# A change to a kernel

A Trainium2 kernel in raw Bass. Each change is traced through the code before it is run; then its result is given, and at the end why.

## The inputs

From the reference program:

~~~python
kernel_name = 'mk_conv_attn_hybrid_d2_conv_nchw256_r4_55dfe7'
~~~

The reference program's inputs, by name, type and shape:

~~~text
x: float32 [32, 64, 56, 56]
L0_conv_weight: float32 [64, 64, 3, 3]
L1_attn_W_q: float32 [64, 32]
L1_attn_W_k: float32 [64, 32]
L1_attn_W_v: float32 [64, 32]
L1_attn_W_o: float32 [32, 64]
L1_attn_b_o: float32 [64]
L1_ffn_Wr: float32 [64, 8]
L1_ffn_br: float32 [8]
L1_ffn_W1: float32 [8, 64, 64]
L1_ffn_b1: float32 [8, 64]
L1_ffn_g1: float32 [8, 64]
L1_ffn_be1: float32 [8, 64]
L1_ffn_m1: float32 [8, 64]
L1_ffn_v1: float32 [8, 64]
L1_ffn_W2: float32 [8, 64, 64]
L1_ffn_b2: float32 [8, 64]
L1_ffn_g2: float32 [8, 64]
L1_ffn_be2: float32 [8, 64]
L1_ffn_m2: float32 [8, 64]
L1_ffn_v2: float32 [8, 64]
L1_ffn_Wo: float32 [8, 64, 64]
L1_ffn_bo: float32 [8, 64]
~~~

## The kernel

This version passes the check below. Parts that the changes do not touch are left out, as marked.

~~~python
import numpy as np
import concourse.bass as bass
from concourse import mybir
from contextlib import ExitStack
F32, F32R = mybir.dt.float32, mybir.dt.float32r
ALU, ACT, AX = mybir.AluOpType, mybir.ActivationFunctionType, mybir.AxisListType
P = 128
C = 64
HW = 56
PAIRS = HW // 2
HALF = PAIRS * HW
S = 2 * HALF
U = 32
HID, EXP = 64, 8
EP = EXP // 2
CH = 4
CW = HALF // CH
CP = PAIRS // CH
QC = 8
QW = HALF // QC
KB = -(-S // P)
SP = KB * P
MC = 7
MW = S // MC
KS = 3 * U
MR = 4
NMR = -(-KB // MR)
AHEAD = 5
PADW = HW + 2
RB = -(-HALF // P)
RW = RB * P
# ... lines 32 to 35 left out
SPLIT = HALF // P
TURNS = [[(slice(0, P), 0, SPLIT), (slice(0, U), SPLIT, SPLIT + 1)],
         [(slice(U, 2 * U), SPLIT, SPLIT + 1), (slice(2 * U, P), SPLIT, SPLIT + 1),
          (slice(0, P), SPLIT + 1, KB - 1), (slice(0, 2 * U), KB - 1, KB)]]
GROUP = 3
ROUNDS = KB // GROUP
TURN = 1
VISIT = TURN * GROUP
BLOCKS = ROUNDS * GROUP
SLOT = QC * BLOCKS
VISITS = SLOT // VISIT
HELD, SUMS = 16, 8
THIRD = 2 * (-(-QW // GROUP))
DVE_LAG = 0
VALUE_AFTER = HELD - VISIT
VISIT_AT, DOOR = 0.0, 1
# ... lines 52 to 54 left out
PREPARE_AT = (0.4, 2.6, 5.3, 7.6, 19.2, 19.9, 25.4, 28.1, 30.6, 32.6, 35.9, 38.6)
# ... lines 56 to 62 left out
    at = n * VISIT + VISIT + VALUE_AFTER + VISIT_AT
# ... lines 64 to 104 left out
        at = PREPARE_AT[n]
# ... lines 106 to 112 left out
    for first, count, start, end, stage in ((0, ahead, BORDER, SLOT - LAST_MAX, "prepare"), (ahead, KB - ahead, 0.5, BORDER - 6, "attend")):
# ... lines 114 to 127 left out
    def __init__(self, slot, use, after, x_use, x_before):
        self.slot, self.use, self.after, self.x_use, self.x_before = slot, use, after, x_use, x_before
# ... lines 130 to 136 left out
    def __init__(self, c):
        self.c, self.parity = c, c % 2
    def count(self, per, n):
        return self.c * per + n
# ... lines 141 to 143 left out
def wait_apart(engine, semaphore, value, passed):
    wait(engine, semaphore, value)
    engine.sem_inc(passed, 1)
ACT_LAG = 0.9
def walk(engine, images, lag, step):
    order = timeline(lag)
    x_total = [0]
    def slot(normalize, prepare, attend, norms):
        stages = {"normalize": normalize, "prepare": prepare, "attend": attend, "norms": norms}
        uses, after, x_uses = {}, {}, {}
        for _, stage, kind, args in order:
# ... lines 155 to 161 left out
        at = attend if attend is not None else norms
        for _, stage, kind, args in order:
            if stages[stage] is not None:
                x_use = x_uses.get((stage, "project", args[:1]) if kind == "divide" else (stage, kind, args))
                place = Place(None if attend is None and norms is None else at, uses.get((kind, args)), after.get((kind, args)),
                              x_use, x_total[0])
                step(stage, kind, stages[stage], place, *args)
        x_total[0] += len(x_uses)
# ... lines 170 to 176 stand in the diff
    with ctx:
        def sb(name, shape, dt=F32):
            return ctx.enter_context(nc.sbuf_tensor(name, shape, dt))
        def sem(name):
            return ctx.enter_context(nc.semaphore(name))
        block, pair = sb("block", [P, P]), sb("pair", [P, P])
        eps5, turned_to = sb("eps5", [P, 1]), sb("turned_to", [P, 1])
        conv_st = sb("conv_st", [P, 4, 3, P], F32R)
        wq_st, wk_st = sb("wq_st", [P, 4, U]), sb("wk_st", [P, 4, U])
        wv_st = sb("wv_st", [P, 2, U])
# ... lines 187 to 193 stand in the diff
        gm, gsq, gvar, gln, gs, gb = (sb(n, [P, 1]) for n in ("gm", "gsq", "gvar", "gln", "gs", "gb"))
        tres, xn = sb("tres", [P, HALF]), sb("xn", [P, HALF])
        sq, rstd = sb("sq", [P, 2, CW]), sb("rstd", [P, 2, CW])
# ... lines 197 to 216 left out
        pb = [ctx.enter_context(nc.psum_tensor(f"bank{j}", [P, 512], F32)) for j in range(8)]
# ... lines 218 to 224 left out
        pad_hi, pad_lo = sem("pad_hi"), sem("pad_lo")
# ... lines 226 to 232 left out
        row_ready = [sem(f"row_ready{r}") for r in range(NMR)]
# ... lines 234 to 245 left out
        with nc.Block() as block1:
            @block1.sync
            def _(sp):
                def load(dst, src):
                    sp.dma_start(dst, src).then_inc(loaded_w, 16)
# ... lines 251 to 265 left out
                def step(stage, kind, im, place, *a):
                    n, par = im.c, im.parity
                    if kind == "fetch":
# ... lines 269 to 275 left out
                        for h in range(2):
                            sp.dma_start(xpk[h * C:(h + 1) * C, :].rearrange("c (r w) -> c r w", w=HW), x_rows[n, h]).then_inc(xpk_loaded, 16)
                    elif kind == "row":
                        r, = a
                        blocks = slice(r * MR, min((r + 1) * MR, KB))
                        n0, n1 = blocks.start * P, min(blocks.stop * P, S)
                        sp.wait_ge(rowmax_ready, im.count(NMR, r + 1))
                        sp.dma_start(row_dram[par, blocks, :].rearrange("b p -> p b"), row_max[:, par, blocks].bitcast(F32),
                                     allow_slow_non_contiguous=True).then_inc(row_bounced, 16)
                        sp.wait_ge(row_bounced, im.count(16 * NMR, 16 * r + 16))
                        sp.dma_start(qs[par][KS:KS + 1, n0:n1].bitcast(F32), row_dram[par:par + 1].rearrange("a b p -> a (b p)")[:, n0:n1]).then_inc(row_ready[r], 16)
                    elif kind == "store":
# ... lines 288 to 293 stand in the diff
                sp.wait_ge(x2_stored, 16 * images)
            @block1.gpsimd
            def _(gp):
# ... lines 297 to 352 left out
            def _(dve):
# ... lines 354 to 373 left out
                def step(stage, kind, im, place, *a):
# ... lines 375 to 405 left out
                    elif stage == "prepare":
# ... lines 407 to 416 left out
                        elif kind == "proj":
# ... lines 418 to 421 left out
                            if n < 2:
                                src = src.rearrange("p (c i) -> p c i", i=QW)
                            dve.wait_ge(part_hi, im.count(4 * CH, 4 * q + n + 1))
                            v.tensor_tensor(dst, src, dst.bitcast(F32), ALU.subtract).then_inc(m_used, 1)
                        elif kind == "values":
                            n, = a
                            dve.wait_ge(v_done, im.count(2, n + 1))
                            for rows, b0, b1 in TURNS[n]:
                                at = (b0 - n * SPLIT) * U
                                last = v.transpose(vs[par][rows, b0:b1, 0:U], xb[rows, at:at + (b1 - b0) * U].rearrange("p (b u) -> p b u", u=U))
# ... lines 432 to 437 stand in the diff
                    elif kind == "divide":
                        c, n = a
                        cols = slice(c * QW, (c + 1) * QW)
                        if n < 2:
                            half = slice(n * QW // 2, (n + 1) * QW // 2)
                            v.reciprocal(rden[:, half], xb[:, QW + half.start:QW + half.stop]).then_inc(divided, 1)
                            return
                        if n == 2:
                            dve.wait_ge(divided, im.count(3 * QC, 3 * c + 2))
                            v.tensor_tensor(xb[:, QW:2 * QW], xb[:, 0:QW], rden[:], ALU.mult).then_inc(divided, 1)
                        else:
                            dve.wait_ge(divided, im.count(3 * QC, 3 * c + 3))
# ... lines 450 to 459 left out
            def _(act):
# ... lines 461 to 463 left out
                def step(stage, kind, im, place, *a):
# ... lines 465 to 481 left out
                    elif stage == "prepare":
# ... lines 483 to 494 left out
                        elif kind == "proj":
                            q, n = a
                            src = m_bank[place.bank()][0:KS, 0:CW]
                            if n < 2:
                                src = src.rearrange("p (c i) -> p c i", i=QW)
                            act.wait_ge(m_done, place.m(place.use + 1))
                            s.activation(proj_cols((qs, ks)[n // 2][par], slice(0, KS), q, n), src, ACT.Copy).then_inc(part_hi, 1)
                    elif kind == "score":
                        c, k = a
                        n = c * KB + k
                        act.wait_ge(s_done, im.count(QC * KB, n + 1))
# ... lines 506 to 511 stand in the diff
                        q, = a
                        if kind == "mean":
                            act.wait_ge(x_used, place.x(place.x_use + 1))
                            s.activation(sq2[:, q % 2, :], piece(xn2, q), ACT.Square).then_inc(sq2_ready, 1)
                        elif kind == "var":
# ... lines 517 to 519 left out
                            s.activation(rstd2[:, q % 2, :], xb[:, 0:CW], ACT.Ln, bias=eps5[:]).then_inc(x_used, 1)
                            act.wait_ge(x_used, place.x(place.x_use + 1))
                            s.activation(rstd2[:, q % 2, :], rstd2[:, q % 2, :], ACT.Exp, scale=-0.5).then_inc(rstd2_ready, 1)
                walk(act, images, ACT_LAG, step)
            @block1.tensor
            def _(pe):
# ... lines 526 to 533 left out
                def step(stage, kind, im, place, *a):
# ... lines 535 to 613 left out
                    elif kind == "values":
# ... lines 615 to 618 left out
                        for j in range(4):
                            blocks = [b for b in range(KB) if n * HALF <= b * P + j * U < (n + 1) * HALF and b * P + j * U < S]
                            at = blocks[0] * P + j * U - n * HALF
                            to = (blocks[0] - n * SPLIT) * U
                            size = len(blocks)
                            moving = turn_view(at, size)
                            last = mm(xb[j * U:(j + 1) * U, to:to + size * U], wv_st[:, n, :], moving, start=True, stop=True)
                        last.then_inc(v_done, 1)
# ... lines 627 to 717 stand in the diff
                links = [0]
                def link(ins):
# ... lines 720 to 933 stand in the diff
def constants():
    n = np.arange(P)
# ... lines 936 to 944 stand in the diff
    nc = bacc.Bacc("TRN2", target_bir_lowering=False, num_devices=1)
    arrays, args = {}, []
    for name, a in [(n, inputs[n]) for n in INPUTS] + list(constants().items()):
        a = np.ascontiguousarray(a)
        arrays[f"in_{name}_dram"] = a
        args.append(nc.dram_tensor(f"in_{name}_dram", a.shape, F32, kind="ExternalInput").ap())
    shape = tuple(inputs["x"].shape)
    out = nc.dram_tensor("out_dram", shape, F32, kind="ExternalOutput").ap()
# ... lines 953 to 955 left out
~~~

## The check

Each version is built for the chip and then run in the instruction-level simulator with its race detector on. The run must end, and the outputs must be finite and agree with the reference within bounds. A version can fail by a data race, a semaphore race, a deadlock, NaN or inf, wrong values, a read of memory that it has not written, or a refusal by the build. The simulator fills memory that was never written with NaN and refuses most reads of bytes that still belong to an earlier tile.

## Change 1, to the kernel above

~~~diff
--- before.py
+++ after.py
@@ -170,7 +170,7 @@
     stage_of = [Image(n) for n in range(images)]
     for n in range(images + 3):
         slot(*(stage_of[n - k] if 0 <= n - k < images else None for k in range(4)))
-def attention_phase(nc, images, x, conv_w, w_q, w_k, w_v, w_o, b_o, ident_in, block_in, pair_in, t2_dram, x2_dram, row_dram, ident, feat):
+def attention_phase(nc, images, x, conv_w, w_q, w_k, w_v, w_o, b_o, ident_in, block_in, pair_in, t2_dram, x2_dram, row_dram, ident, feat, xin, experts):
     x_rows = x.rearrange("i c (r a) w -> i a c r w", a=2)
     x_flat = x.rearrange("i c h w -> i c (h w)")
     ctx = ExitStack()
@@ -187,7 +187,6 @@
         wo_st, den_st = sb("wo_st", [P, C]), sb("den_st", [P, C])
         ones = sb("ones", [P, U])
         bo_col = sb("bo_col", [P, 1])
-        xin = sb("xin", [P, S])
         xpk = sb("xpk", [P, HALF])
         pad = sb("pad", [P, HW + 2, PADW], F32R)
         stats, mv2 = sb("stats", [P, MC, 6]), sb("mv2", [P, 2])
@@ -288,6 +287,10 @@
                         sp.wait_ge(xn2_ready, im.count(CH, CH))
                         sp.dma_start(t2_dram[n].rearrange("a c n -> (a c) n"), t2[:, par, :]).then_inc(t2_stored[par], 16)
                         sp.dma_start(x2_dram[n].rearrange("a c n -> (a c) n"), xn2[:]).then_inc(x2_stored, 16)
+                        if n == images - 2:
+                            sp.wait_ge(pad_hi, images * CH)
+                            sp.wait_ge(pad_lo, images * CH)
+                            experts.load(sp)
                 walk(sp, images, 0.0, step)
                 for j in range(2):
                     sp.wait_ge(t2_stored[j], 16 * images // 2)
@@ -432,6 +435,10 @@
                             last.then_inc(x_used, 1)
                     elif kind == "project":
                         c, = a
+                        if c == QC - 3 and im.c == images - 1:
+                            experts.zero(dve)
+                        if c == QC - 1 and im.c == images - 1:
+                            experts.fold(dve)
                         dve.wait_ge(proj_done, im.count(QC, c + 1))
                         if c == 0 and im.c:
                             wait(dve, t2_stored[par], im.c // 2 * 16)
@@ -506,6 +513,8 @@
                         s.activation(probs[:, held(c, k), :], s_bank[n % 3][:, 0:2 * QW], ACT.Exp, scale=SCALE).then_inc(p_ready, 1)
                     elif kind == "gather":
                         c, = a
+                        if c == QC - 2 and im.c == images - 1:
+                            experts.roots(act)
                         act.wait_ge(o_done, im.count(QC, c + 1))
                         s.activation(osb[:, c % 2, :], o_bank[:, 0:2 * QW], ACT.Copy).then_inc(o_saved, 1)
                     elif stage == "norms" and kind in ("mean", "var"):
@@ -627,91 +636,203 @@
                 walk(pe, images, 0.0, step)
 def rows_of(w):
     return w.rearrange("(e a) h k -> a h e k", a=2)
-def expert_phase(nc, images, w_r, b_r, w1, b1, g1, be1, m1, v1, w2, b2, g2, be2, m2, v2, w3, b3, select_in,
-                 t2_dram, x2_dram, out, ident, feat):
+class Parameters:
+    def __init__(self, nc, sem, spare, w_r, b_r, w1, b1, g1, be1, m1, v1, w2, b2, g2, be2, m2, v2, w3, b3):
+        self.nc = nc
+        self.spare, self.used = spare, 0
+        self.w_r, self.b_r, self.w1, self.w2, self.w3, self.b3, self.g2, self.v2 = w_r, b_r, w1, w2, w3, b3, g2, v2
+        self.firsts = (("b1", b1), ("g1", g1), ("be1", be1), ("m1", m1), ("v1", v1))
+        self.seconds = (("b2", b2), ("g2", g2), ("be2", be2), ("m2", m2), ("v2", v2))
+        self.loaded, self.zeroed, self.logs_ready, self.powers_ready, self.chain, self.ready = (
+            sem(n) for n in ("par_loaded", "par_zeroed", "par_logs", "par_powers", "par_chain", "par_ready"))
+        self.w1f = self.carve(P, EXP * HID).rearrange("p (e h) -> p e h", e=EXP)
+        self.w2f = self.carve(P, EXP * HID).rearrange("p (e h) -> p e h", e=EXP)
+        self.w3f = self.carve(P, EP * C).rearrange("p (e h) -> p e h", e=EP)
+        self.g2row, self.s2row = self.carve(P, EXP * HID), self.carve(P, EXP * HID)
+        self.cols = {n: self.carve(P, 2 * EP) for n, _ in self.firsts}
+        self.cols.update({n: self.carve(P, EP) for n, _ in self.seconds})
+        self.tmp = {n: self.carve(P, 2 * EP if n[-1] == "1" else EP)
+                    for n in ("l1", "r1", "s1", "d1", "p1", "c1", "l2", "r2", "s2", "d2", "p2", "c2", "n2")}
+        self.c2_st = self.carve(P, EP * EXP).rearrange("p (e n) -> p e n", e=EP)
+        self.eps3 = self.carve(P, 1)
+        self.b3f = self.carve(EXP, C)
+        self.wr_sb, self.br_row = self.carve(P, EXP), self.carve(P, EXP)
+    def carve(self, rows, size):
+        at, self.used = self.used, self.used + size
+        return self.spare[0:rows, at:at + size]
+    LOADS = 16 * (2 * 19 + 4)
+    def load(self, sp):
+        def load(dst, src):
+            sp.dma_start(dst, src).then_inc(self.loaded, 16)
+        for h in range(2):
+            rows = slice(h * C, (h + 1) * C)
+            load(self.w1f[rows], self.w1.rearrange("e d h -> d e h"))
+            load(self.w2f[rows], self.w2.rearrange("e h k -> h e k"))
+            load(self.wr_sb[rows], self.w_r)
+            load(self.w3f[rows], rows_of(self.w3)[h])
+            for name, src in self.firsts + self.seconds:
+                sp.dma_start(self.cols[name][rows, 0:EP], src.rearrange("(e a) h -> a h e", a=2)[h], allow_slow_non_contiguous=True).then_inc(self.loaded, 16)
+            for name, src in self.firsts:
+                sp.dma_start(self.cols[name][rows, EP:2 * EP], src.rearrange("(e a) h -> a h e", a=2)[1 - h], allow_slow_non_contiguous=True).then_inc(self.loaded, 16)
+        load(self.b3f, self.b3)
+        load(self.br_row, self.b_r.partition_broadcast(P))
+        load(self.g2row, self.g2.rearrange("e k -> (e k)").partition_broadcast(P))
+        load(self.s2row, self.v2.rearrange("e k -> (e k)").partition_broadcast(P))
+    def roots(self, act):
+        s, tmp, cols = self.nc.scalar, self.tmp, self.cols
+        act.wait_ge(self.loaded, self.LOADS)
+        act.wait_ge(self.zeroed, 2)
+        s.activation(tmp["l1"], cols["v1"], ACT.Ln, bias=self.eps3)
+        s.activation(tmp["l2"], cols["v2"], ACT.Ln, bias=self.eps3)
+        s.activation(self.s2row, self.s2row, ACT.Ln, bias=self.eps3).then_inc(self.logs_ready, 1)
+        act.wait_ge(self.logs_ready, 1)
+        s.activation(tmp["r1"], tmp["l1"], ACT.Exp, scale=-0.5)
+        s.activation(tmp["r2"], tmp["l2"], ACT.Exp, scale=-0.5)
+        s.activation(self.s2row, self.s2row, ACT.Exp, scale=-0.5).then_inc(self.powers_ready, 1)
+    def zero(self, dve):
+        v = self.nc.vector
+        dve.wait_ge(self.loaded, self.LOADS)
+        v.memset(self.c2_st, 0.0).then_inc(self.zeroed, 1)
+        v.memset(self.eps3, 1e-3).then_inc(self.zeroed, 1)
+    def fold(self, dve):
+        v, tmp, cols = self.nc.vector, self.tmp, self.cols
+        links = [0]
+        def link(ins):
+            links[0] += 1
+            ins.then_inc(self.chain, 1)
+            dve.wait_ge(self.chain, links[0])
+        dve.wait_ge(self.zeroed, 2)
+        dve.wait_ge(self.powers_ready, 1)
+        for n in "12":
+            v.tensor_tensor(tmp["s" + n], cols["g" + n], tmp["r" + n], ALU.mult)
+            link(v.tensor_tensor(tmp["d" + n], cols["b" + n], cols["m" + n], ALU.subtract))
+            link(v.tensor_tensor(tmp["p" + n], tmp["d" + n], tmp["s" + n], ALU.mult))
+            link(v.tensor_tensor(tmp["c" + n], tmp["p" + n], cols["be" + n], ALU.add))
+        v.tensor_scalar(tmp["n2"], tmp["c2"], -1.0, None, ALU.mult)
+        link(v.tensor_tensor(self.s2row, self.s2row, self.g2row, ALU.mult))
+        v.tensor_tensor(self.w2f, self.w2f, self.s2row.rearrange("p (e m) -> p e m", e=EXP), ALU.mult)
+        for e in range(EXP):
+            rows = slice((e % 2) * HID, (e % 2 + 1) * HID)
+            last = v.tensor_copy(self.c2_st[rows, e // 2, e:e + 1], tmp["c2"][rows, e // 2:e // 2 + 1])
+        last.then_inc(self.ready, 1)
+class Unit:
+    def __init__(self, n, groups):
+        self.n = n
+        self.e, self.pair = n % EP, n // EP
+        self.p = self.pair % 2
+        self.piece, self.at = self.pair // (2 * groups), self.pair % (2 * groups) * 2
+        self.half, self.r = self.piece // CH, self.piece % CH
+def expert_phase(nc, images, par, t2_dram, x2_dram, gate_dram, out, ident, feat):
     out_rows = out.rearrange("i c (r a) w -> i a c r w", a=2)
     groups = images // 4
+    units = [Unit(n, groups) for n in range(2 * CH * groups * 2 * EP)]
+    pairs = units[::EP]
+    per_piece = len(pairs) // (2 * CH)
+    tmp = par.tmp
     ctx = ExitStack()
     with ctx:
         def sb(name, shape, dt=F32):
             return ctx.enter_context(nc.sbuf_tensor(name, shape, dt))
         def sem(name):
             return ctx.enter_context(nc.semaphore(name))
-        eps3 = sb("eps3", [P, 1])
-        select = sb("select", [EXP, EP, P])
-        w1f = sb("w1f", [P, EXP, HID])
-        w2f = sb("w2f", [P, EXP, HID])
-        w3f = sb("w3f", [P, EP, C])
-        g2row, v2row, r2row, s2row = (sb(n, [P, EXP * HID]) for n in ("g2row", "v2row", "r2row", "s2row"))
-        cols = {n: sb("col_" + n, [P, 2 * EP if n[-1] == "1" else EP]) for n in ("b1", "g1", "be1", "m1", "v1", "b2", "g2", "be2", "m2", "v2")}
-        tmp = {n: sb("tmp_" + n, [P, 2 * EP if n[-1] == "1" else EP])
-               for n in ("l1", "r1", "s1", "d1", "p1", "c1", "l2", "r2", "s2", "d2", "p2", "c2", "n2")}
-        c2_st = sb("c2_st", [P, EP, EXP])
-        b3f, b3w = sb("b3f", [EXP, C]), sb("b3w", [EXP, 2, C])
-        wr_sb, br_row = sb("wr_sb", [P, EXP]), sb("br_row", [P, EXP])
+        b3w = sb("b3w", [EXP, 2, C])
         NB = 2 * RB
         logits, shifted, powers, gates = (sb(n, [P, NB, EXP]) for n in ("logits", "shifted", "powers", "gates"))
         top, total, inverse = sb("top", [P, NB]), sb("total", [P, NB]), sb("inverse", [P, NB])
         gates_t = sb("gates_t", [EXP, 2 * RW])
-        gate_w = sb("gate_w", [P, EP, CW])
-        bias_w = sb("bias_w", [P, CW])
-        xs = sb("xs", [P, 4, CW])
+        gate_w = sb("gate_w", [P, 2, EP, CW])
+        bias_w = sb("bias_w", [P, 2 * CH, CW])
+        xs = sb("xs", [P, 2, 2, CW])
         res = sb("res", [P, 2, CW])
         h1, h2 = sb("h1", [P, 2, 2, CW]), sb("h2", [P, 2, 2, CW])
         fin = sb("fin", [P, 2, CW])
-        pb = [ctx.enter_context(nc.psum_tensor(f"ebank{j}", [P, 2, 512], F32)) for j in range(4)]
-        bank1, bank2, bank3, bank4 = pb
-        a_bank = (bank1, bank4)
-        loaded, filled, cols_ready, row_ready, chain, w_ready = (sem(n) for n in ("loaded2", "filled2", "cols_ready", "rows_ready2", "chain2", "w_ready2"))
-        c2_ready, b3_done, logits_done, shift_ready, powers_ready, gates_ready, turned, turn_saved = (
-            sem(n) for n in ("c2_ready", "b3_done", "logits_done", "shift_ready", "powers_ready", "gates_ready", "turned", "turn_saved"))
-        half_done = sem("half_done")
-        gate_done, gate_saved, gate_passed = sem("gate_done"), sem("gate_saved"), sem("gate_passed")
-        xs_loaded, res_loaded = ([sem(f"{n}{p}") for p in range(2)] for n in ("xs_loaded", "res_loaded"))
-        a_done, c_done, res_ready, fin_ready, stored = ([sem(f"{n}{p}") for p in range(2)] for n in ("a_done", "c_done", "res_ready", "fin_ready", "stored"))
-        tile_passed = sem("tile_passed")
-        a_half, h1_ready, b_done, h2_ready = (
-            sem(n) for n in ("a_half", "h1_ready", "b_done", "h2_ready"))
-        TURN_BANKS = -(-NB // 4)
+        l1_bank = [ctx.enter_context(nc.psum_tensor(f"l1_bank{j}", [P, 512], F32)) for j in range(3)]
+        l2_bank = ctx.enter_context(nc.psum_tensor("l2_bank", [P, 2, 512], F32))
+        even_bank = [ctx.enter_context(nc.psum_tensor(f"even_bank{j}", [P, 512], F32)) for j in range(2)]
+        odd_bank = ctx.enter_context(nc.psum_tensor("odd_bank", [P, 512], F32))
+        chain = sem("chain2")
+        b3_done, logits_done, shift_ready, powers_ready, gates_ready, turned, turn_saved = (
+            sem(n) for n in ("b3_done", "logits_done", "shift_ready", "powers_ready", "gates_ready", "turned", "turn_saved"))
+        b3_ready, gates_stored, bias_done, bias_saved = (sem(n) for n in ("b3_ready", "gates_stored", "bias_done", "bias_saved"))
+        xs_loaded, res_loaded, gates_loaded = ([sem(f"{n}{p}") for p in range(2)] for n in ("xs_loaded", "res_loaded", "gates_loaded"))
+        xs_used, l3_done, res_ready, odd_used, fin_ready, stored = (
+            [sem(f"{n}{p}") for p in range(2)] for n in ("xs_used", "l3_done", "res_ready", "odd_used", "fin_ready", "stored"))
+        l1_done, h1_ready, l2_done, h2_ready = (sem(n) for n in ("l1_done", "h1_ready", "l2_done", "h2_ready"))
+        def part(dram, q, j):
+            return dram[q.at + j, q.half, :, q.r * CW:(q.r + 1) * CW]
+        def load_pair(sp, q):
+            for j in range(2):
+                sp.dma_start(xs[0:C, q.p, j, :], part(x2_dram, q, j)).then_inc(xs_loaded[q.p], 16)
+                sp.dma_start(xs[C:P, q.p, j, :], part(x2_dram, q, j ^ 1)).then_inc(xs_loaded[q.p], 16)
+        def load_res(sp, q):
+            for h in range(2):
+                sp.dma_start(res[h * C:(h + 1) * C, q.p, :], part(t2_dram, q, h)).then_inc(res_loaded[q.p], 16)
+        def load_gates(sp, piece):
+            at = piece // CH * RW + piece % CH * CW
+            for a in range(2):
+                src = gate_dram.rearrange("(e a) n -> a e n", a=2)[a, :, at:at + CW]
+                sp.dma_start(gate_w[a * HID:(a + 1) * HID, piece % 2, :, :], src.partition_broadcast(HID)).then_inc(gates_loaded[piece % 2], 16)
+        TURNS = -(-NB // 4)
+        turn_bank = even_bank
+        def turn_cols(n):
+            return slice(4 * n * P, min(4 * n + 4, NB) * P)
+        def turns_for(piece):
+            return (piece // CH * RW + piece % CH * CW + CW - 1) // (4 * P) + 1
+        def store(gp, q):
+            gp.wait_ge(fin_ready[q.p], q.pair // 2 + 1)
+            for h in range(2):
+                dst = out_rows[q.at + h, q.half, :, q.r * CP:(q.r + 1) * CP, :]
+                gp.dma_start(dst, fin[h * C:(h + 1) * C, q.p, :].rearrange("c (r w) -> c r w", w=HW)).then_inc(stored[q.p], 16)
         with nc.Block() as block2:
             @block2.sync
             def _(sp):
-                def load(dst, src):
-                    sp.dma_start(dst, src).then_inc(loaded, 16)
-                load(select[:], select_in)
-                for h in range(2):
-                    load(w1f[h * C:(h + 1) * C, :, :], w1.rearrange("e d h -> d e h"))
-                    load(w2f[h * C:(h + 1) * C, :, :], w2.rearrange("e h k -> h e k"))
-                    load(wr_sb[h * C:(h + 1) * C, :], w_r)
-                    load(w3f[h * C:(h + 1) * C, :, :], rows_of(w3)[h])
-                    for name, src in (("b1", b1), ("g1", g1), ("be1", be1), ("m1", m1), ("v1", v1), ("b2", b2), ("g2", g2), ("be2", be2), ("m2", m2), ("v2", v2)):
-                        sp.dma_start(cols[name][h * C:(h + 1) * C, 0:EP], src.rearrange("(e a) h -> a h e", a=2)[h], allow_slow_non_contiguous=True).then_inc(loaded, 16)
-                    for name, src in (("b1", b1), ("g1", g1), ("be1", be1), ("m1", m1), ("v1", v1)):
-                        sp.dma_start(cols[name][h * C:(h + 1) * C, EP:2 * EP], src.rearrange("(e a) h -> a h e", a=2)[1 - h], allow_slow_non_contiguous=True).then_inc(loaded, 16)
-                load(b3f[:], b3)
-                load(br_row[:], b_r.partition_broadcast(P))
-                load(g2row[:], g2.rearrange("e k -> (e k)").partition_broadcast(P))
-                load(v2row[:], v2.rearrange("e k -> (e k)").partition_broadcast(P))
-            LOADS = 16 * (1 + 2 * 19 + 4)
+                for q in pairs[0:2]:
+                    load_pair(sp, q)
+                    load_res(sp, q)
+                for n in range(TURNS):
+                    sp.wait_ge(turn_saved, n + 1)
+                    sp.dma_start(gate_dram[:, turn_cols(n)], gates_t[:, turn_cols(n)]).then_inc(gates_stored, 16)
+                    for piece in range(2):
+                        if turns_for(piece) == n + 1:
+                            sp.wait_ge(gates_stored, 16 * n + 16)
+                            load_gates(sp, piece)
+                sp.wait_ge(gates_stored, 16 * TURNS)
+                for q in pairs[1:]:
+                    before = pairs[(q.n // EP) - 1]
+                    if q.n // EP >= 2:
+                        sp.wait_ge(xs_used[q.p], q.pair // 2)
+                        load_pair(sp, q)
+                    if q.pair % per_piece == 0 and q.piece + 1 < 2 * CH:
+                        sp.wait_ge(h2_ready, q.n)
+                        load_gates(sp, q.piece + 1)
+                    if q.n // EP >= 2:
+                        sp.wait_ge(fin_ready[q.p], q.pair // 2)
+                        load_res(sp, q)
             @block2.gpsimd
             def _(gp):
-                gp.memset(c2_st[:], 0.0).then_inc(filled, 1)
-                gp.memset(eps3[:], 1e-3).then_inc(filled, 1)
+                for q in pairs:
+                    gp.wait_ge(res_loaded[q.p], 32 * (q.pair // 2 + 1))
+                    gp.wait_ge(bias_saved, q.piece + 1)
+                    gp.tensor_tensor(res[:, q.p, :], res[:, q.p, :], bias_w[:, q.piece, :], ALU.add).then_inc(res_ready[q.p], 1)
+                    if q.pair:
+                        store(gp, pairs[q.pair - 1])
+                store(gp, pairs[-1])
+                for p in range(2):
+                    gp.wait_ge(stored[p], 32 * len(pairs) // 2)
             @block2.scalar
             def _(act):
                 s = nc.scalar
-                act.preload_act_table_set("natural_log_exp_and_others")
-                act.wait_ge(loaded, LOADS)
-                act.wait_ge(filled, 2)
-                s.activation(tmp["l1"][:], cols["v1"][:], ACT.Ln, bias=eps3[:])
-                s.activation(tmp["l2"][:], cols["v2"][:], ACT.Ln, bias=eps3[:])
-                s.activation(r2row[:], v2row[:], ACT.Ln, bias=eps3[:]).then_inc(row_ready, 1)
-                act.wait_ge(row_ready, 1)
-                s.activation(tmp["r1"][:], tmp["l1"][:], ACT.Exp, scale=-0.5)
-                s.activation(tmp["r2"][:], tmp["l2"][:], ACT.Exp, scale=-0.5)
-                s.activation(s2row[:], r2row[:], ACT.Exp, scale=-0.5).then_inc(row_ready, 1)
                 act.wait_ge(shift_ready, 1)
                 s.activation(powers[:], shifted[:], ACT.Exp).then_inc(powers_ready, 1)
+                for n in range(2 * CH):
+                    act.wait_ge(bias_done, n + 1)
+                    s.activation(bias_w[:, n, :], l1_bank[n % 3][:, 0:CW], ACT.Copy).then_inc(bias_saved, 1)
+                for u in units:
+                    act.wait_ge(l1_done, u.n + 1)
+                    for j in range(2):
+                        at = j * EP + u.e
+                        s.activation(h1[:, u.n % 2, j, :], l1_bank[(2 * u.n + j) % 3][:, 0:CW], ACT.Relu,
+                                     bias=tmp["c1"][:, at:at + 1], scale=tmp["s1"][:, at:at + 1]).then_inc(h1_ready, 1)
             @block2.vector
             def _(dve):
                 v = nc.vector
@@ -720,214 +841,130 @@
                     links[0] += 1
                     ins.then_inc(chain, 1)
                     dve.wait_ge(chain, links[0])
-                dve.wait_ge(loaded, LOADS)
-                dve.wait_ge(filled, 2)
-                dve.wait_ge(row_ready, 2)
-                for n in "12":
-                    v.tensor_tensor(tmp["s" + n][:], cols["g" + n][:], tmp["r" + n][:], ALU.mult)
-                    link(v.tensor_tensor(tmp["d" + n][:], cols["b" + n][:], cols["m" + n][:], ALU.subtract))
-                    link(v.tensor_tensor(tmp["p" + n][:], tmp["d" + n][:], tmp["s" + n][:], ALU.mult))
-                    link(v.tensor_tensor(tmp["c" + n][:], tmp["p" + n][:], cols["be" + n][:], ALU.add))
-                v.tensor_scalar(tmp["n2"][:], tmp["c2"][:], -1.0, None, ALU.mult)
-                link(v.tensor_tensor(s2row[:], s2row[:], g2row[:], ALU.mult))
-                v.tensor_tensor(w2f[:], w2f[:], s2row[:].rearrange("p (e m) -> p e m", e=EXP), ALU.mult)
-                for e in range(EXP):
-                    rows = slice((e % 2) * HID, (e % 2 + 1) * HID)
-                    last = v.tensor_copy(c2_st[rows, e // 2, e:e + 1], tmp["c2"][rows, e // 2:e // 2 + 1])
-                last.then_inc(c2_ready, 1)
                 dve.wait_ge(b3_done, 1)
-                v.tensor_tensor(b3w[:, 0, :], bank4[0:EXP, 0, 0:C], b3f[:], ALU.add)
-                v.tensor_tensor(b3w[:, 1, :], bank4[0:EXP, 0, 0:C], b3f[:], ALU.add)
+                v.tensor_tensor(b3w[:, 0, :], odd_bank[0:EXP, 0:C], par.b3f, ALU.add)
+                v.tensor_tensor(b3w[:, 1, :], odd_bank[0:EXP, 0:C], par.b3f, ALU.add).then_inc(b3_ready, 1)
                 dve.wait_ge(logits_done, 1)
-                link(v.scalar_tensor_tensor(logits[:], bank4[:, 1, 0:NB * EXP].rearrange("p (b e) -> p b e", e=EXP), 1.0 / images,
-                                            br_row[:].rearrange("p (b e) -> p b e", b=1).broadcast_to([P, NB, EXP]), ALU.mult, ALU.add))
+                for h in range(2):
+                    last = v.scalar_tensor_tensor(logits[:, h * RB:(h + 1) * RB, :], l2_bank[:, h, 0:RB * EXP].rearrange("p (b e) -> p b e", e=EXP), 1.0 / images,
+                                                  par.br_row.rearrange("p (b e) -> p b e", b=1).broadcast_to([P, RB, EXP]), ALU.mult, ALU.add)
+                link(last)
                 link(v.tensor_reduce(top[:], logits[:], AX.X, ALU.max))
                 v.tensor_tensor(shifted[:], logits[:], top[:].rearrange("p (b e) -> p b e", e=1).broadcast_to([P, NB, EXP]), ALU.subtract).then_inc(shift_ready, 1)
                 dve.wait_ge(powers_ready, 1)
                 link(v.tensor_reduce(total[:], powers[:], AX.X, ALU.add))
                 link(v.reciprocal(inverse[:], total[:]))
                 v.tensor_tensor(gates[:], powers[:], inverse[:].rearrange("p (b e) -> p b e", e=1).broadcast_to([P, NB, EXP]), ALU.mult).then_inc(gates_ready, 1)
-                for n in range(TURN_BANKS):
-                    b1_, b0_ = min(4 * n + 4, NB), 4 * n
+                for n in range(TURNS):
+                    cols = turn_cols(n)
                     dve.wait_ge(turned, n + 1)
-                    v.tensor_copy(gates_t[:, b0_ * P:b1_ * P], bank3[0:EXP, n % 2, 0:(b1_ - b0_) * P]).then_inc(turn_saved, 1)
+                    v.tensor_copy(gates_t[:, cols], turn_bank[n % 2][0:EXP, 0:cols.stop - cols.start]).then_inc(turn_saved, 1)
+                def first_half(q):
+                    dve.wait_ge(l3_done[q.p], q.pair // 2 + 1)
+                    dve.wait_ge(res_ready[q.p], q.pair // 2 + 1)
+                    v.tensor_tensor(res[:, q.p, :], odd_bank[:, 0:CW], res[:, q.p, :], ALU.add).then_inc(odd_used[q.p], 1)
+                def second_half(q):
+                    dve.wait_ge(odd_used[q.p], q.pair // 2 + 1)
+                    if q.pair >= 2:
+                        dve.wait_ge(stored[q.p], 32 * (q.pair // 2))
+                    v.tensor_tensor(fin[:, q.p, :], even_bank[q.p][:, 0:CW], res[:, q.p, :], ALU.add).then_inc(fin_ready[q.p], 1)
+                for u in units:
+                    if u.n % (EP * per_piece) == 0:
+                        dve.wait_ge(gates_loaded[u.piece % 2], 32 * (u.piece // 2 + 1))
+                    dve.wait_ge(l2_done, u.n + 1)
+                    v.scalar_tensor_tensor(h2[:, u.n % 2, :, :], l2_bank[:, :, 0:CW], tmp["n2"][:, u.e:u.e + 1],
+                                           gate_w[:, u.piece % 2, u.e:u.e + 1, :].broadcast_to([P, 2, CW]), ALU.max, ALU.mult).then_inc(h2_ready, 1)
+                    if u.pair and u.e == 0:
+                        first_half(pairs[u.pair - 1])
+                    if u.pair and u.e == 1:
+                        second_half(pairs[u.pair - 1])
+                first_half(pairs[-1])
+                second_half(pairs[-1])
             @block2.tensor
             def _(pe):
                 mm = nc.tensor.matmul
-                pe.wait_ge(c2_ready, 1)
+                pe.wait_ge(par.ready, 1)
                 for e in range(EP):
-                    last = mm(bank4[0:EXP, 0, 0:C], c2_st[:, e, :], w3f[:, e, :], start=e == 0, stop=e == EP - 1)
+                    last = mm(odd_bank[0:EXP, 0:C], par.c2_st[:, e, :], par.w3f[:, e, :], start=e == 0, stop=e == EP - 1)
                 last.then_inc(b3_done, 1)
-                for b in range(NB):
-                    if b == RB:
-                        last.then_inc(half_done, 1)
-                        pe.wait_ge(half_done, 1)
-                    rows = slice(b // RB * C, (b // RB + 1) * C)
-                    at = b % RB * P
-                    last = mm(bank4[:, 1, b * EXP:(b + 1) * EXP], feat[rows, at:at + P], wr_sb[rows, :], start=True, stop=True)
+                for b in range(RB):
+                    for h in range(2):
+                        rows = slice(h * C, (h + 1) * C)
+                        last = mm(l2_bank[:, h, b * EXP:(b + 1) * EXP], feat[rows, b * P:(b + 1) * P], par.wr_sb[rows], start=True, stop=True)
                 last.then_inc(logits_done, 1)
                 pe.wait_ge(gates_ready, 1)
-                for n in range(TURN_BANKS):
+                for n in range(TURNS):
                     if n >= 2:
                         pe.wait_ge(turn_saved, n - 1)
                     for b in range(4 * n, min(4 * n + 4, NB)):
-                        last = mm(bank3[0:EXP, n % 2, b % 4 * P:(b % 4 + 1) * P], gates[:, b, :], ident[:], start=True, stop=True)
+                        last = mm(turn_bank[n % 2][0:EXP, b % 4 * P:(b % 4 + 1) * P], gates[:, b, :], ident[:], start=True, stop=True)
                     last.then_inc(turned, 1)
-        class Turn:
-            def __init__(self, half, r, g=0):
-                self.half, self.r, self.g = half, r, g
-            def count(self, per, n):
-                return self.half * (CH * groups * per) + self.r * (groups * per) + self.g * per + n
-            def block_count(self, per, n):
-                return self.half * (CH * per) + self.r * per + n
-        def turns(engine, prologue, body, drain=None):
-            with engine.Fori(0, 2) as half:
-                with engine.Fori(0, CH) as r:
-                    if prologue is not None:
-                        prologue(Turn(half, r))
-                    body(Turn(half, r, 0), False)
-                    with engine.Fori(1, groups) as g:
-                        body(Turn(half, r, g), True)
-                    if drain is not None:
-                        drain(Turn(half, r, groups))
-        def part(dram, turn, j):
-            return dram[bass.ds(turn.g * 4 + j, 1), bass.ds(turn.half, 1), :, bass.ds(turn.r * CW, CW)].rearrange("i a c n -> (i a c) n")
-        with nc.Block() as block3:
-            @block3.sync
-            def _(sp):
-                def body(turn, _):
-                    for p in range(2):
-                        sp.wait_ge(a_done[p], turn.count(1, 0))
-                        for j in (2 * p, 2 * p + 1):
-                            sp.dma_start(xs[0:C, j, :], part(x2_dram, turn, j)).then_inc(xs_loaded[p], 16)
-                            sp.dma_start(xs[C:P, j, :], part(x2_dram, turn, j ^ 1)).then_inc(xs_loaded[p], 16)
-                    for p in range(2):
-                        sp.wait_ge(fin_ready[p], turn.count(1, 0))
-                        for h in range(2):
-                            sp.dma_start(res[h * C:(h + 1) * C, p, :], part(t2_dram, turn, 2 * p + h)).then_inc(res_loaded[p], 16)
-                turns(sp, None, body)
-            @block3.gpsimd
-            def _(gp):
-                def body(turn, _):
-                    for p in range(2):
-                        gp.wait_ge(res_loaded[p], turn.count(32, 32))
-                        if p == 0:
-                            gp.wait_ge(gate_saved, turn.block_count(EP + 1, EP + 1))
-                        gp.tensor_tensor(res[:, p, :], res[:, p, :], bias_w[:], ALU.add).then_inc(res_ready[p], 1)
-                    for p in range(2):
-                        gp.wait_ge(fin_ready[p], turn.count(1, 1))
-                        for h in range(2):
-                            dst = out_rows[bass.ds(turn.g * 4 + 2 * p + h, 1), bass.ds(turn.half, 1), :, bass.ds(turn.r * CP, CP), :]
-                            gp.dma_start(dst.rearrange("i a c r w -> (i a c) r w"), fin[h * C:(h + 1) * C, p, :].rearrange("c (r w) -> c r w", w=HW)).then_inc(stored[p], 16)
-                turns(gp, None, body)
-                for p in range(2):
-                    gp.wait_ge(stored[p], 16 * 2 * 2 * CH * groups)
-            @block3.scalar
-            def _(act):
-                s = nc.scalar
-                def prologue(turn):
-                    act.wait_ge(fin_ready[1], turn.block_count(groups, 0))
-                    act.wait_ge(res_ready[1], turn.block_count(groups, 0))
-                    for e in range(EP + 1):
-                        act.wait_ge(gate_done, turn.block_count(EP + 1, e + 1))
-                        s.activation(gate_w[:, e, :] if e < EP else bias_w[:], bank4[:, e % 2, 0:CW], ACT.Copy).then_inc(gate_saved, 1)
-                def body(turn, _):
-                    for n in range(2 * EP):
-                        act.wait_ge(a_half, turn.count(2 * EP, n + 1))
-                        e = n % EP
-                        for j in range(2):
-                            at = j * EP + e
-                            last = s.activation(h1[:, n % 2, j, :], a_bank[n % 2][:, j, 0:CW], ACT.Relu, bias=tmp["c1"][:, at:at + 1], scale=tmp["s1"][:, at:at + 1])
-                        last.then_inc(h1_ready, 1)
-                turns(act, prologue, body)
-            @block3.vector
-            def _(dve):
-                v = nc.vector
-                def body(turn, carried):
-                    for n in range(2 * EP):
-                        e = n % EP
-                        if n == 0:
-                            dve.wait_ge(gate_saved, turn.block_count(EP + 1, EP))
-                        dve.wait_ge(b_done, turn.count(2 * EP, n + 1))
-                        v.scalar_tensor_tensor(h2[:, n % 2, :, :], bank2[:, :, 0:CW], tmp["n2"][:, e:e + 1],
-                                               gate_w[:, e:e + 1, :].broadcast_to([P, 2, CW]), ALU.max, ALU.mult).then_inc(h2_ready, 1)
-                        if n == 0 and carried:
-                            finish(turn, -1)
-                        if n == EP:
-                            finish(turn, 0)
-                def finish(turn, p):
-                    now, p = turn.count(1, p + 1 if p == 0 else 0), p % 2
-                    dve.wait_ge(c_done[p], now)
-                    dve.wait_ge(res_ready[p], now)
-                    dve.wait_ge(stored[p], now * 32 - 32)
-                    v.tensor_tensor(fin[:, p, :], bank3[:, p, 0:CW], res[:, p, :], ALU.add).then_inc(fin_ready[p], 1)
-                def drain(turn):
-                    finish(turn, -1)
-                turns(dve, None, body, drain)
-            @block3.tensor
-            def _(pe):
-                mm = nc.tensor.matmul
-                def prologue(turn):
-                    for e in range(EP + 1):
-                        wait_apart(pe, gate_saved, turn.block_count(EP + 1, max(e - 1, 0)), gate_passed)
-                        weights = select[:, e, :] if e < EP else b3w[:].rearrange("e a c -> e (a c)")
-                        mm(bank4[:, e % 2, 0:CW], weights, gates_t[:, bass.ds(turn.half * RW + turn.r * CW, CW)], start=True, stop=True).then_inc(gate_done, 1)
-                def layer1(turn, n):
-                    p, e = n // EP, n % EP
-                    if e == 0:
-                        pe.wait_ge(xs_loaded[p], turn.count(64, 64))
-                    wait_apart(pe, h1_ready, turn.count(2 * EP, max(n - 1, 0)), tile_passed)
-                    bank = a_bank[n % 2]
+                pe.wait_ge(b3_ready, 1)
+                for n in range(2 * CH):
+                    at = n // CH * RW + n % CH * CW
+                    pe.wait_ge(turn_saved, turns_for(n))
+                    if n >= 3:
+                        pe.wait_ge(bias_saved, n - 2)
+                    mm(l1_bank[n % 3][:, 0:CW], b3w[:].rearrange("e a c -> e (a c)"), gates_t[:, at:at + CW], start=True, stop=True).then_inc(bias_done, 1)
+                pe.wait_ge(bias_saved, 2 * CH)
+                def layer1(u):
+                    if u.e == 0:
+                        pe.wait_ge(xs_loaded[u.p], 64 * (u.pair // 2 + 1))
+                    if u.n:
+                        pe.wait_ge(h1_ready, 2 * u.n - 1)
                     for half, rows in enumerate((slice(0, C), slice(C, P))):
-                        for out, of, side in ((rows, e * 2, 0), (slice(C - half * C, P - half * C), e * 2 + 1, 1)):
-                            last = mm(bank[out, half, 0:CW], w1f[rows, of, :], xs[rows, 2 * p + side, :], start=True, stop=True)
-                    last.then_inc(a_half, 1)
-                def layer2(turn, n):
-                    if n >= 0:
-                        pe.wait_ge(h2_ready, turn.count(2 * EP, n))
-                    else:
-                        pe.wait_ge(h2_ready, turn.count(2 * EP, -1))
-                    wait_apart(pe, h1_ready, turn.count(2 * EP, n + 1), tile_passed)
+                        bank = l1_bank[(2 * u.n + half) % 3]
+                        for out_rows_, of, side in ((rows, u.e * 2, 0), (slice(C - half * C, P - half * C), u.e * 2 + 1, 1)):
+                            last = mm(bank[out_rows_, 0:CW], par.w1f[rows, of, :], xs[rows, u.p, side, :], start=True, stop=True)
+                    last.then_inc(l1_done, 1)
+                def layer2(u):
+                    if u.n:
+                        pe.wait_ge(h2_ready, u.n)
+                    pe.wait_ge(h1_ready, 2 * u.n + 2)
                     for half, rows in enumerate((slice(0, C), slice(C, P))):
                         for side in range(2):
                             which = side ^ half
-                            out = slice(which * C, (which + 1) * C)
-                            last = mm(bank2[out, half, 0:CW], w2f[rows, n % EP * 2 + which, :], h1[rows, n % 2, side, :], start=True, stop=True)
-                            if half + side == 0 and n % EP == EP - 1:
-                                last.then_inc(a_done[n // EP % 2], 1)
-                    last.then_inc(b_done, 1)
-                def layer3(turn, n):
-                    p, e = n // EP % 2, n % EP
-                    if e == 0:
-                        pe.wait_ge(fin_ready[p], turn.count(1, 0))
-                    pe.wait_ge(h2_ready, turn.count(2 * EP, n + 1))
-                    for j in range(2):
-                        last = mm(bank3[j * C:(j + 1) * C, p, 0:CW], w3f[:, e, :], h2[:, n % 2, j, :], start=e == 0, stop=e == EP - 1)
-                    if e == EP - 1:
-                        last.then_inc(c_done[p], 1)
-                def body(turn, carried):
-                    for n in range(2 * EP):
-                        if n == 1 and not carried:
-                            pe.wait_ge(gate_saved, turn.block_count(EP + 1, EP + 1))
-                        layer1(turn, n)
-                        if n >= 1 or carried:
-                            layer2(turn, n - 1)
-                        if n >= 2 or carried:
-                            layer3(turn, n - 2)
-                def drain(turn):
-                    layer2(turn, -1)
-                    layer3(turn, -2)
-                    layer3(turn, -1)
-                turns(pe, prologue, body, drain)
+                            to = slice(which * C, (which + 1) * C)
+                            last = mm(l2_bank[to, half, 0:CW], par.w2f[rows, u.e * 2 + which, :], h1[rows, u.n % 2, side, :], start=True, stop=True)
+                            if half + side == 0 and u.e == EP - 1:
+                                last.then_inc(xs_used[u.p], 1)
+                    last.then_inc(l2_done, 1)
+                def layer3(u):
+                    if u.e == 0 and u.pair >= 2:
+                        pe.wait_ge(fin_ready[u.p], u.pair // 2)
+                    if u.e == 0 and u.pair:
+                        pe.wait_ge(odd_used[1 - u.p], (u.pair + 1) // 2)
+                    pe.wait_ge(h2_ready, u.n + 1)
+                    for rows, bank in ((slice(0, C), even_bank[u.p]), (slice(C, P), odd_bank)):
+                        for j in range(2):
+                            last = mm(bank[j * C:(j + 1) * C, 0:CW], par.w3f[rows, u.e, :], h2[rows, u.n % 2, j, :], start=u.e == 0, stop=u.e == EP - 1)
+                    if u.e == EP - 1:
+                        last.then_inc(l3_done[u.p], 1)
+                for u in units:
+                    layer1(u)
+                    if u.n >= 1:
+                        layer2(units[u.n - 1])
+                    if u.n >= 2:
+                        layer3(units[u.n - 2])
+                layer2(units[-1])
+                layer3(units[-2])
+                layer3(units[-1])
 def build(nc, images, x, conv_w, w_q, w_k, w_v, w_o, b_o, w_r, b_r, w1, b1, g1, be1, m1, v1,
-          w2, b2, g2, be2, m2, v2, w3, b3, ident_in, block_in, pair_in, select_in, out):
+          w2, b2, g2, be2, m2, v2, w3, b3, ident_in, block_in, pair_in, out):
     t2_dram = nc.dram_tensor("t2_dram", (images, 2, C, HALF), F32).ap()
     x2_dram = nc.dram_tensor("x2_dram", (images, 2, C, HALF), F32).ap()
     row_dram = nc.dram_tensor("row_dram", (2, NMR * MR, P), F32).ap()
-    with nc.sbuf_tensor("ident", [P, P], F32) as ident, nc.sbuf_tensor("feat", [P, RW], F32) as feat:
-        attention_phase(nc, images, x, conv_w, w_q, w_k, w_v, w_o, b_o, ident_in, block_in, pair_in, t2_dram, x2_dram, row_dram, ident, feat)
-        expert_phase(nc, images, w_r, b_r, w1, b1, g1, be1, m1, v1, w2, b2, g2, be2, m2, v2, w3, b3, select_in,
-                     t2_dram, x2_dram, out, ident, feat)
+    gate_dram = nc.dram_tensor("gate_dram", (EXP, 2 * RW), F32).ap()
+    ctx = ExitStack()
+    with ctx:
+        def sem(name):
+            return ctx.enter_context(nc.semaphore(name))
+        ident = ctx.enter_context(nc.sbuf_tensor("ident", [P, P], F32))
+        feat = ctx.enter_context(nc.sbuf_tensor("feat", [P, RW], F32))
+        xin = ctx.enter_context(nc.sbuf_tensor("xin", [P, S], F32))
+        par = Parameters(nc, sem, xin, w_r, b_r, w1, b1, g1, be1, m1, v1, w2, b2, g2, be2, m2, v2, w3, b3)
+        attention_phase(nc, images, x, conv_w, w_q, w_k, w_v, w_o, b_o, ident_in, block_in, pair_in, t2_dram, x2_dram, row_dram, ident, feat, xin, par)
+        expert_phase(nc, images, par, t2_dram, x2_dram, gate_dram, out, ident, feat)
 INPUTS = ["x", "L0_conv_weight", "L1_attn_W_q", "L1_attn_W_k", "L1_attn_W_v", "L1_attn_W_o", "L1_attn_b_o", "L1_ffn_Wr", "L1_ffn_br",
           "L1_ffn_W1", "L1_ffn_b1", "L1_ffn_g1", "L1_ffn_be1", "L1_ffn_m1", "L1_ffn_v1",
           "L1_ffn_W2", "L1_ffn_b2", "L1_ffn_g2", "L1_ffn_be2", "L1_ffn_m2", "L1_ffn_v2", "L1_ffn_Wo", "L1_ffn_bo"]
@@ -936,9 +973,7 @@
     ident = np.eye(P, dtype=np.float32)
     block = (n[:, None] // C == n[None, :] // C).astype(np.float32) / C
     pair = (n[:, None] // 2 == n[None, :] // 2).astype(np.float32) / 2
-    expert = 2 * np.arange(EP)[:, None] + n[None, :] // HID
-    select = (np.arange(EXP)[:, None, None] == expert[None]).astype(np.float32)
-    return {"ident": ident, "block": block, "pair": pair, "select": select}
+    return {"ident": ident, "block": block, "pair": pair}
 def kernel(**inputs):
     import concourse.bacc as bacc
     from concourse.bass_utils import run_bass_kernel_spmd
~~~

### Trace

1. Hunks in order.
- `attention_phase` gains `xin` and `experts`; its own `xin` allocation moves to `build`.
- SP: after the store of image `images - 2` it waits for `pad_hi`, `pad_lo`, then calls `experts.load`.
- DVE: `zero` before project QC-3 and `fold` before project QC-1 of the last image. ACT: `roots` before gather QC-2.
- New `Parameters` carves weights from `xin`. New `Unit` replaces the Fori turns.
- `expert_phase`: gates bounce through `gate_dram`; layer 3 is split into `even_bank[p]` and `odd_bank`; `l1_bank` rotates over three; block3 merges into block2. `select` is gone.

2. Do the carvings fit xin? Weights and rows take 512+512+256+512+512=2304. Then `cols` 5*8+5*4=60, `tmp` 6*8+7*4=76, then 32+1+64+8+8. The total is 2553 of S=3136 elements, with no overlap, since `self.used` advances on each call. PSUM: 3+2+2+1=8 banks. The expert phase drops many buffers, so no space problem arises.

3. Is `LOADS` right? Per h: four loads, ten `cols`, five swapped `cols`, so 19; two halves plus four gives 42, and `LOADS = 16 * (2 * 19 + 4)`. The wait is on the full total, so shared in-flight DMAs cannot satisfy it early.

4. Does the load overwrite live xin? At slot images+1, attend holds image images-1 and norms holds images-2; normalize of the last image ran in slot images-1. SP waits for `images * CH` on both pad semaphores. Their increments and xin's other readers are in left-out lines; no printed line contradicts four per image. This stays open but unproven.

5. Can these waits form a cycle? DVE project 5 waits for `loaded`, which needs SP past `xn2_ready` of images-2, produced by norms in the same slot. The relative position of the last norm piece and project 5 lies in the left-out timeline. ACT at gather 6 waits for `zeroed` 2, given by DVE before project 5's own wait; DVE at project 7 waits for `powers_ready`, given before gather 6's own wait. Of the gathers, project 5 needs none after gather 5. Those two links run forward.

6. Chains in `roots` and `fold`: the Ln on `s2row` increments `logs_ready` and is waited before the in-place Exp. `d` is linked after `s`, `p` and `c` are linked, and `n2` follows the link on c2. `w2f` follows the link on `s2row`. `c2_st` copies follow `zeroed` 2. `ready` sits on the last copy; PE waits for `par.ready`, and DVE's own `b3_done` follows from it. ACT reads c1 and s1 after `shift_ready`, which is downstream too.

7. Logits: row half h goes to `l2_bank[:, h]`, so row tiles 0 and 64 never share a bank here; the Trainium skill's PSUM page says that different row tiles cannot access the same bank at the same time. 13*8=104 columns per bank are read as [P,13,8]. PE's next `l2_bank` write follows `gates_ready`, after DVE's read.

8. Turns: NB=26, TURNS=7; the last covers columns 3072:3328. Turn n waits for `turn_saved >= n-1`, freeing turn n-2's even bank. `turns_for`: piece 0 → 391//512+1=1; piece 1 → 2; piece 4 → 2055//512+1=5; piece 7 → 3231//512+1=7. Bias 7 therefore waits for all seven, freeing both even banks before layer 3. `gates_stored` is waited at 16 with one store issued, at 32 with two, and at 112 at the end. So no partial count can mislead, and every `gate_dram` read follows its write.

9. Bias: bank n%3, with `bias_saved >= n-2` from n=3, so bias n-3 has been read. `bias_saved >= 8` precedes layer 1. `b3_ready` covers both b3w copies and DVE's read of `odd_bank`.

10. Layer 1 rotation: unit u writes tiles 2u and 2u+1. The banks last held tiles 2u-3 and 2u-2; `h1_ready >= 2u-1` covers tiles through 2u-2. Tile 2u-1, perhaps still being read by ACT, has the third bank. For u=1, tiles 2,3 go to banks 2,0 and tile 1 is in bank 1. Within a unit each half has its own bank, so its row tiles stay apart.

11. h1 and h2 slots: `layer1(u)` follows `layer2(u-2)` on PE, so ACT's rewrite of h1[u%2] after `l1_done` is safe. DVE writes h2[u%2] after `l2_done >= u+1`; `layer2(u)` follows `layer3(u-2)`. The TensorE page states that MATMULs complete in program order. `l2_bank` is freed by `h2_ready >= u`.

12. Math of the mapping: half 0 gives even/img0 and odd/img1, half 1 gives odd/img0 and even/img1, and swapped columns `EP:2*EP` supply its scale. Layer 2 with `which = side ^ half` returns even to rows 0:64, odd to 64:128, image by bank. `gate_w` rows a*64 hold expert 2e+a. Layer 3 sums even experts in `even_bank` and odd in `odd_bank`, and DVE adds both to res. The values agree.

13. Layer 3 banks: pair 1 waits `odd_used[0] >= 1`, pair 2 `odd_used[1] >= 1`, pair 3 `odd_used[0] >= 2`; even banks wait `fin_ready[p] >= pair//2`. Is there a cycle? At unit 4 DVE writes h2(4), then waits `l3_done[0]`; PE's layer3(3) needs only `h2_ready >= 4`. `layer2(5)` needs 5, given before that wait. layer3(4) needs `odd_used[0]`, which then arrives. It advances.

14. SP reloads: xs for pair 2 waits `xs_used[0] >= 1`, attached after layer 1 of pair 0's last unit. Gates for piece+1 wait `h2_ready >= q.n`, so the same-parity slot is finished. res waits `fin_ready[p]`. With groups=1, pair 2 waits h2 of 8 units, needing only pairs 0 and 1, whose data was preloaded. The gates for piece 1 came in the turn loop.

15. GpSimd: add(0), add(1), store(0), add(2), store(1). add(2) needs SP's res reload after fin(0). DVE fin(2) waits `stored[0] >= 32`, issued before add(2). No cycle; the operands are all SBUF, legal for that engine. Final waits equal 32 per pair.

16. Names: `select` is removed from signature, constants and use together; the argument order matches `INPUTS` then three constants. The expert block no longer preloads a table set; the Trainium skill's ScalarE page says the compiler back end places loads where needed.

17. Weighing: the printed lines show no race, wrong index or cycle. The riskiest new access is the parameter DMA into `xin`, closed by `sp.wait_ge(pad_hi, images * CH)` and its pair. The residual risk is a hang if DVE's project 5 comes before its last norm piece, or a race from an unseen xin reader. The forecast is a pass.

Verdict before the run: it passes the check (chance of passing: 77 in 100).

### Result

The version passed the check. It also gave the right result on a Trainium2 chip.

## Why change 1 passed

A near version failed with a semaphore race:

~~~text
SemaphoreRace: SP (I-89745) increments semaphore 172:gates_loaded from 32 to 48 and is not ordered after DVE (I-93145)'s wait for it >= 32, which can be met by SP (I-89740) (incremented it to 16), SP (I-89741) (incremented it to 32) and also by SP (I-89741) (incremented it to 32) and this update: on hardware the wait may pass after either.
~~~

From that version to this one:

~~~diff
--- before.py
+++ after.py
@@ -754,7 +754,6 @@
         b3_done, logits_done, shift_ready, powers_ready, gates_ready, turned, turn_saved = (
             sem(n) for n in ("b3_done", "logits_done", "shift_ready", "powers_ready", "gates_ready", "turned", "turn_saved"))
-        b3_ready, gates_stored, gates_loaded, bias_done, bias_saved = (
-            sem(n) for n in ("b3_ready", "gates_stored", "gates_loaded", "bias_done", "bias_saved"))
-        xs_loaded, res_loaded = ([sem(f"{n}{p}") for p in range(2)] for n in ("xs_loaded", "res_loaded"))
+        b3_ready, gates_stored, bias_done, bias_saved = (sem(n) for n in ("b3_ready", "gates_stored", "bias_done", "bias_saved"))
+        xs_loaded, res_loaded, gates_loaded = ([sem(f"{n}{p}") for p in range(2)] for n in ("xs_loaded", "res_loaded", "gates_loaded"))
         xs_used, l3_done, res_ready, odd_used, fin_ready, stored = (
             [sem(f"{n}{p}") for p in range(2)] for n in ("xs_used", "l3_done", "res_ready", "odd_used", "fin_ready", "stored"))
@@ -773,5 +772,5 @@
             for a in range(2):
                 src = gate_dram.rearrange("(e a) n -> a e n", a=2)[a, :, at:at + CW]
-                sp.dma_start(gate_w[a * HID:(a + 1) * HID, piece % 2, :, :], src.partition_broadcast(HID)).then_inc(gates_loaded, 16)
+                sp.dma_start(gate_w[a * HID:(a + 1) * HID, piece % 2, :, :], src.partition_broadcast(HID)).then_inc(gates_loaded[piece % 2], 16)
         TURNS = -(-NB // 4)
         turn_bank = even_bank
@@ -872,5 +871,5 @@
                 for u in units:
                     if u.n % (EP * per_piece) == 0:
-                        dve.wait_ge(gates_loaded, 32 * (u.piece + 1))
+                        dve.wait_ge(gates_loaded[u.piece % 2], 32 * (u.piece // 2 + 1))
                     dve.wait_ge(l2_done, u.n + 1)
                     v.scalar_tensor_tensor(h2[:, u.n % 2, :, :], l2_bank[:, :, 0:CW], tmp["n2"][:, u.e:u.e + 1],
~~~

The easiest place to break is the gate prefetch. SP issues `load_gates` for pieces 0 and 1 inside the turn loop. It waits there for DVE's copies through `turn_saved`, but nothing there orders piece 1's load after DVE's wait on the gate loads, or after the completion of piece 0's loads. Each piece adds two increments of 16.

The near version used one `gates_loaded` for both pieces. DVE's first wait, for 32, could be met by piece 0's two DMAs, or by one of them together with piece 1's. The message shows this: SP (I-89745) raises the count from 32 to 48, unordered with DVE (I-93145)'s wait for 32. That I-89745 is piece 1's first load is likely; the message does not name the piece. The DMA page gives the same rule: in-flight DMAs sharing a semaphore can fill each other's count.

Here `gates_loaded[piece % 2]` holds only piece 0's 32 when DVE waits for `32 * (u.piece // 2 + 1)` = 32. Parity alone would not be enough. Piece 2 raises semaphore 0 again, but SP first passes `sp.wait_ge(h2_ready, q.n)`, where q.n is the first unit of piece 1. By then DVE has passed its piece-0 wait and written every h2 of piece 0, so both the count and the `gate_w` slot are free. The same holds two pieces at a time up to piece 7.

The trace in hindsight. The forecast was right. Step 14 came closest: "Gates for piece+1 wait `h2_ready >= q.n`, so the same-parity slot is finished" closes the data reuse and contains an ordering that makes the later increments safe. The trace never asked why pieces 0 and 1, prefetched with nothing that orders piece 1's load after DVE's wait for piece 0 or after the completion of piece 0's loads, need separate semaphores. Step 8 made the partial-count test only for `gates_stored`, and step 17 ranked the `xin` load as riskiest instead.

Steps 4 and 5 rested on left-out lines: the pad increments, other `xin` readers and the timeline. The pass settles them for the run made: no hang, and no race reported on `xin`. The chip run gave the right result.

To carry over. When loads into a double buffer are prefetched and the second is ordered neither after the consumer's wait for the first nor after the first's completion, check that each slot has its own completion semaphore, and that the next increment of that semaphore is issued only after the consumer has passed its earlier wait, or after the increments that wait counts have arrived.
